# A change to a kernel

A Trainium2 kernel in raw Bass. Each change is traced through the code before it is run; then its result is given, and at the end why.

## The inputs

From the reference program:

~~~python
kernel_name = 'mk_decoder_postln_d1_seqx_r4_4ad5f7'
~~~

The reference program's inputs, by name, type and shape:

~~~text
x: float32 [16, 256, 256]
ctx_1024: float32 [16, 77, 256]
mask_BxSxS2_if1: int32 [16, 256, 77]
L0_attn_Wq: float32 [256, 1024]
L0_attn_Wk: float32 [256, 1024]
L0_attn_Wv: float32 [256, 1024]
L0_attn_Wo: float32 [1024, 256]
L0_attn_Wa: float32 [256, 16]
L0_attn_ba: float32 [16]
L0_xattn_Wq: float32 [256, 256]
L0_xattn_bq: float32 [256]
L0_xattn_Wk: float32 [256, 256]
L0_xattn_bk: float32 [256]
L0_xattn_Wv: float32 [256, 256]
L0_xattn_bv: float32 [256]
L0_xattn_Wo: float32 [256, 256]
L0_xattn_bo: float32 [256]
L0_ffn_router_w: float32 [8, 256]
L0_ffn_gate_w: float32 [8, 256, 512]
L0_ffn_gate_b: float32 [8, 512]
L0_ffn_up_w: float32 [8, 256, 512]
L0_ffn_up_b: float32 [8, 512]
L0_ffn_down_w: float32 [8, 512, 256]
L0_ffn_down_b: float32 [8, 256]
~~~

## The kernel

This version passes the check below. Parts that the changes do not touch are left out, as marked.

~~~python
from contextlib import ExitStack
import concourse.bass as bass
from concourse import mybir
F32 = mybir.dt.float32
F32R = mybir.dt.float32r
BF16 = mybir.dt.bfloat16
I32 = mybir.dt.int32
U32 = mybir.dt.uint32
ALU = mybir.AluOpType
ACT = mybir.ActivationFunctionType
AX = mybir.AxisListType
P = 128
LN_EPS = 1e-5
META = 4
class Shapes:
    def __init__(self, x, wq, ctx, gate_w):
        self.counted = []
        self.B, self.N, self.D = x.shape
        self.NB = self.N // P
        self.KC = self.D // P
        self.H = 16
        self.DH = wq.shape[1] // self.H
        self.PAIRS = self.H // 2
        self.S2 = ctx.shape[1]
        self.E, _, self.FF = gate_w.shape
    def semaphore(self, nc, name):
        self.counted.append(nc.alloc_semaphore(name))
# ... lines 28 to 32 left out
class CrossInputs:
    def __init__(self, nc, sh, ctx, ctx_in, mask, wq, bq, wk, bk, wv, bv, wo, bo, router_w):
        D, KC, NB, S2, E = sh.D, sh.KC, sh.NB, sh.S2, sh.E
        ROWS = sh.B * S2
        CB = -(-ROWS // P)
        self.sources = (ctx_in, mask, wq, bq, wk, bk, wv, bv, wo, bo, router_w)
        self.FULL, self.LEFT = ROWS // P, ROWS % P
        def sb(name, shape, dt=F32):
            return ctx.enter_context(nc.sbuf_tensor(name, shape, dt))
        self.ident = sb("ident", [P, P])
        self.w_raw = [sb(f"b_w_raw{n}", [P, KC, D]) for n in range(4)]
        self.bq_col, self.bk_col = sb("b_bq_col", [P, KC]), sb("b_bk_col", [P, KC])
        self.bv_rows, self.bo_rows = sb("b_bv_rows", [P, D]), sb("b_bo_rows", [P, D])
        self.rw_rows, self.ctx_rows = sb("b_rw_rows", [E, D]), sb("b_ctx_rows", [P, CB, D])
        self.mask_in = sb("b_mask_in", [P, NB, S2], I32)
        self.wT = [sb(f"b_wT{n}", [P, KC, D]) for n in range(4)]
        self.rwT, self.ctxT = sb("b_rwT", [P, KC, E]), sb("b_ctxT", [P, KC, ROWS])
        self.first_half, self.pair_mask = sb("b_first_half", [P, P // 32]), sb("b_pair_mask", [P, 2])
        self.bk_masked = sb("b_bk_masked", [P, 2, KC])
# ... lines 52 to 58 stand in the diff
    def turns(self):
        return 4 + 1 + self.CB // 2
    def turn(self, pe, n, bank):
        KC, ident = self.KC, self.ident
        if n < 4:
            for k in range(KC):
                for o in range(KC):
                    mm = pe.transpose(bank[:, (k * KC + o) * P:(k * KC + o + 1) * P],
                                      self.w_raw[n][:, o, k * P:(k + 1) * P], ident[:])
        elif n == 4:
            for k in range(KC):
                mm = pe.transpose(bank[:, k * self.E:(k + 1) * self.E], self.rw_rows[:, k * P:(k + 1) * P],
                                  ident[0:self.E, 0:self.E])
        else:
            for k in range(KC):
                for half in range(2):
                    j = 2 * (n - 5) + half
                    rows, first = self.block_rows(j), (2 * k + half) * P
                    mm = pe.transpose(bank[:, first:first + rows], self.ctx_rows[0:rows, j, k * P:(k + 1) * P],
                                      ident[0:rows, 0:rows])
        return mm
    def keep(self, act, n, bank):
        KC = self.KC
        if n < 4:
            return act.copy(self.wT[n][:], bank.rearrange("p (k d) -> p k d", k=KC))
        if n == 4:
            return act.copy(self.rwT[:], bank[:, 0:KC * self.E].rearrange("p (k e) -> p k e", k=KC))
# ... lines 86 to 97 stand in the diff
            for k in range(KC):
                sp.dma_start(wo_slots[:, k, :, t, :], wo_heads[:, k, :, t, :]).then_inc(loaded, 16)
# ... lines 100 to 119 stand in the diff
            return ctx.enter_context(nc.sbuf_tensor(name, shape, dt))
        def ps(name, shape, dt=F32):
            return ctx.enter_context(nc.psum_tensor(name, shape, dt))
        def sem(name):
            return sh.semaphore(nc, name)
        w_raw = [sb(f"a_w_raw{n}", [P, KC, PW]) for n in range(2)]
        w_hi = [sb(f"a_w_hi{n}", [P, KC, PW], F32R) for n in range(3)]
        w_lo = [sb(f"a_w_lo{n}", [P, KC, PW], F32R) for n in range(3)]
        wo_hi, wo_lo = sb("a_wo_hi", [P, PAIRS, D], F32R), sb("a_wo_lo", [P, PAIRS, D], F32R)
# ... lines 129 to 145 stand in the diff
        decay = [sb(f"a_decay{h}", [P, TRI]) for h in range(2)]
        probs, key_sum = sb("a_probs", [P, 2, TRI]), sb("a_key_sum", [P, 2, P])
        ln_den, rden = sb("a_ln_den", [P, N]), [sb(f"a_rden{n}", [P, N]) for n in range(2)]
        oT = [sb(f"a_oT{n}", [P, N]) for n in range(2)]
# ... lines 150 to 152 left out
        ln_var, rstd = sb("a_ln_var", [P, NB]), sb("a_rstd", [P, NB])
        eps_col, den_eps = sb("a_eps_col", [P, 1]), sb("a_den_eps", [P, 1])
# ... lines 155 to 167 stand in the diff
        small_loaded = sem("a_small_loaded")
        w_hi_done, w_lo_done = sem("a_w_hi_done"), sem("a_w_lo_done")
# ... lines 170 to 184 stand in the diff
        keys_summed, o_made, ln_done, rden_done = (
            sem("a_keys_summed"), sem("a_o_made"), sem("a_ln_done"), sem("a_rden_done"))
# ... lines 187 to 192 left out
        x1_rows = x1_dram.rearrange("b (k p) d -> b p k d", p=P)
        x1_bo_rows = x1_bo_dram.rearrange("b (k p) d -> b p k d", p=P)
# ... lines 195 to 203 stand in the diff
        def all_sequences(eng, sequence):
            for b in range(B):
# ... lines 206 to 213 left out
        def _(sp):
# ... lines 215 to 217 left out
            for n, w in enumerate((wq, wk, wv, wo)):
# ... lines 219 to 221 left out
            def load_x(b):
                sp.wait_ge(xT_made, b)
                sp.dma_start(x_in[:], x_rows[b]).then_inc(x_in_loaded, 16)
            def load_residual(b):
                sp.wait_ge(resid_done, b)
                sp.dma_start(x_res[:], x_rows[b]).then_inc(x_res_loaded, 16)
            def store_x1(b):
                sp.wait_ge(x1_ready, b + 1)
# ... lines 230 to 250 stand in the diff
            pool.memset(ident[:], 0.0).then_inc(consts_step, 1)
# ... lines 252 to 273 stand in the diff
                    pool.wait_ge(decay_exp[h], b * PAIRS + g + 1)
                    pool.sem_inc(pool_turns, 1)
                    d = decay[h][:, :].rearrange("p (t i) -> p t i", i=P)[:, 0:3:2, :]
                    pool.affine_select(out=d, in_=d, compare_op=ALU.is_ge, fill=0.0, base=0,
                                       pattern=[[0, 2], [1, P]], channel_multiplier=-1)\
                        .then_inc(decay_masked[h], 1)
            def sum_keys(b, g):
                for h in range(2):
                    pool.wait_ge(probs_done[h], b * PAIRS + g + 1)
                pool.sem_inc(pool_turns, 1)
                pool.tensor_tensor(key_sum[:], probs[:, :, P:N], probs[:, :, N:TRI], ALU.add).then_inc(keys_summed, 1)
            def low_oT(b, g):
                pool.wait_ge(oT_hi_done, b * PAIRS + g + 1)
                pool.sem_inc(pool_turns, 1)
                pool.tensor_tensor(oT_lo[g % 2][:], oT[g % 2][:], oT_hi[g % 2][:].bitcast(F32), ALU.subtract).then_inc(oT_lo_done, 1)
# ... lines 289 to 301 left out
            pool.affine_select(out=first_half[:], in_=first_half[:], compare_op=ALU.is_ge, fill=0.0, base=0,
                               pattern=[[-32, P // 32]], channel_multiplier=1).then_inc(halves_step, 1)
            pool.wait_ge(halves_step, 2)
            pool.affine_select(out=first_half[:], in_=first_half[:], compare_op=ALU.is_ge, fill=0.0, base=15,
                               pattern=[[32, P // 32]], channel_multiplier=-1).then_inc(halves_step, 1)
        @block.scalar
        def _(act):
            act.preload_act_table_set("natural_log_exp_and_others")
            def high_weights(n):
                act.wait_ge(raw_loaded[n], 16)
                act.copy(w_parts[n][0][:], raw_view(n)).then_inc(w_hi_done, 1)
            def x_hi(b):
                act.wait_ge(xT_made, b + 1)
                act.copy(xT_hi[:], ps_mix[:].rearrange("p (k n) -> p k n", k=KC)).then_inc(x_hi_done, 1)
            def exp_qk(b, g):
                act.wait_ge(qk_made, b * PAIRS + g + 1)
                act.wait_ge(qk_done, b * PAIRS + g)
                act.activation(qk_exp[:], ps_qk[:], ACT.Exp)
                act.activation(qk_relu[:], ps_qk[:], ACT.Relu).then_inc(qk_kept, 1)
            def log_decay(b):
# ... lines 322 to 354 stand in the diff
                act.wait_ge(o_made, n + 1)
                act.activation(ln_den[:], ps_o[g % 2][:, 1, :], ACT.Ln, bias=den_eps[:]).then_inc(ln_done, 1)
# ... lines 357 to 359 left out
                act.activation(rden[g % 2][:], ln_den[:], ACT.Exp, scale=-1.0).then_inc(rden_done, 1)
            def high_oT(b, g):
# ... lines 362 to 364 left out
                act.copy(oT_hi[g % 2][:], oT[g % 2][:]).then_inc(oT_hi_done, 1)
            def root(b):
                act.wait_ge(var_ready, b + 1)
                act.activation(ln_var[:], mv[:, :, 1], ACT.Ln, bias=eps_col[:]).then_inc(rstd_step, 1)
                act.wait_ge(rstd_step, 2 * b + 1)
# ... lines 370 to 384 stand in the diff
                        before, _, pair = back(b, par, g, 2)
                        high_oT(before, pair)
# ... lines 387 to 397 left out
            act.copy(wa_hi[:], wa_raw[:]).then_inc(wa_hi_done, 1)
# ... lines 399 to 401 left out
            for g in range(PAIRS):
                exp_qk(0, g)
                if g in (0, 1):
# ... lines 405 to 415 stand in the diff
            high_oT(B - 1, PAIRS - 1)
            def keep_cross(n):
                act.wait_ge(cross_turned, n + 1)
                cross.keep(act, n, banks[n % len(banks)]).then_inc(cross_kept, 1)
# ... lines 420 to 422 left out
            for n in range(EARLY_TURNS, cross.turns()):
                keep_cross(n)
        @block.vector
        def _(vec):
            def low_weights(n):
                hi, lo = w_parts[n]
                vec.wait_ge(w_hi_done, n + 1)
                vec.tensor_tensor(lo[:], raw_view(n), hi[:].bitcast(F32), ALU.subtract).then_inc(w_lo_done, 1)
            def x_lo(b):
                vec.wait_ge(x_hi_done, b + 1)
                vec.tensor_tensor(xT_lo[:], ps_mix[:].rearrange("p (k n) -> p k n", k=KC), xT_hi[:].bitcast(F32),
                                  ALU.subtract).then_inc(x_lo_done, 1)
# ... lines 435 to 456 stand in the diff
                    vec.wait_ge(s_made, (b - 1) * PAIRS + g + 1)
                vec.scalar_tensor_tensor(qk[g][:], qk_exp[:], 1.0, qk_relu[:], ALU.min, ALU.add).then_inc(qk_done, 1)
            def weigh(b, g):
                vec.wait_ge(s_made, b * PAIRS + g + 1)
                vec.wait_ge(o_made, b * PAIRS + g)
                for h in range(2):
                    vec.wait_ge(decay_masked[h], b * PAIRS + g + 1)
                    vec.tensor_tensor(probs[:, h, :], ps_s[h][:, 0:TRI], decay[h][:], ALU.mult)\
                        .then_inc(probs_done[h], 1)
            def normalise(b, g):
# ... lines 467 to 470 left out
                vec.tensor_tensor(oT[g % 2][:], ps_o[g % 2][:, 0, :], rden[g % 2][:], ALU.mult).then_inc(oT_done, 1)
            def add_residual(b):
# ... lines 473 to 475 left out
                vec.tensor_tensor(resid[:], ps_y[:], x_res[:], ALU.add).then_inc(resid_done, 1)
# ... lines 477 to 480 left out
                vec.sem_inc(vec_turns, 1)
# ... lines 482 to 484 left out
            def scale_x1(b):
                vec.wait_ge(rstd_step, 2 * b + 2)
                vec.wait_ge(x1_stored, 32 * b)
                for blk in range(NB):
                    last = vec.tensor_scalar(x1[:, blk, :], resid[:, blk, :], mv[:, blk, 0:1], rstd[:, blk:blk + 1],
                                             ALU.subtract, ALU.mult)
# ... lines 491 to 512 stand in the diff
                    if g == 4 and has(b, -1):
                        scale_x1(b - 1)
# ... lines 515 to 518 left out
            vec.tensor_tensor(wa_lo[:], wa_raw[:], wa_hi[:].bitcast(F32), ALU.subtract).then_inc(wa_lo_done, 1)
            vec.tensor_scalar(ba_shift[:], ba_col[:], DECAY_SHIFT, None, ALU.add).then_inc(wa_lo_done, 1)
# ... lines 521 to 523 left out
            vec.wait_ge(consts_ready, 1)
            for g in range(PAIRS - 1):
# ... lines 526 to 533 stand in the diff
            normalise(B - 1, PAIRS - 1)
# ... lines 535 to 537 left out
            vec.tensor_reduce(cross.pair_mask[:, 0:1], cross.first_half[:], AX.X, ALU.add).then_inc(halves_step, 1)
            vec.wait_ge(halves_step, 4)
            vec.tensor_scalar(cross.pair_mask[:, 1:2], cross.pair_mask[:, 0:1], -1.0, 1.0, ALU.mult, ALU.add).then_inc(halves_step, 1)
            vec.wait_ge(halves_step, 5)
            for side in range(2):
                vec.tensor_scalar(cross.bk_masked[:, side, :], cross.bk_col[:], cross.pair_mask[:, side:side + 1], None, ALU.mult)
        @block.tensor
        def _(pe):
            def split_product(out, pairs):
                steps = [(lh, rh, ll, rl) for (lh, ll), (rh, rl) in pairs]
                todo = [p for lh, rh, ll, rl in steps for p in ((lh, rh), (lh, rl), (ll, rh))]
                for n, (l, r) in enumerate(todo):
                    mm = pe.matmul(out, l, r, start=(n == 0), stop=(n == len(todo) - 1))
# ... lines 551 to 557 stand in the diff
                                          x_in[:, blk, k * P:(k + 1) * P], ident[:])
                mm.then_inc(xT_made, 1)
            def project_qk(b, g):
                pe.wait_ge(x_lo_done, b + 1)
                pe.wait_ge(qk_kept, b * PAIRS + g)
                cols = slice(g * P, (g + 1) * P)
                for n in range(2):
                    mm = split_product(ps_qk[:, n, :], [
                        ((w_hi[n][:, k, cols], w_lo[n][:, k, cols]), (xT_hi[:, k, :], xT_lo[:, k, :]))
                        for k in range(KC)])
# ... lines 568 to 611 stand in the diff
                    pe.wait_ge(probs_done[h], b * PAIRS + g)
                for out, j, i in ((slice(0, N), slice(0, P), slice(0, N)), (slice(N, TRI), slice(P, N), slice(P, N))):
                    for h in range(2):
                        rows = slice(h * DH, (h + 1) * DH)
                        mm = pe.matmul(ps_s[h][:, out], qk[g][rows, 1, j], qk[g][rows, 0, i], start=True, stop=True)
                mm.then_inc(s_made, 1)
            def weighted_values(b, par, g):
                n = b * PAIRS + g
                pe.wait_ge(v_done, VU * (b + 1))
                if exists(b, g, 2):
                    pe.wait_ge(oT_done, n - 1)
                for h in range(2):
                    pe.wait_ge(probs_done[h], n + 1)
                out = [ps_o[g % 2][h * DH:(h + 1) * DH, :, :] for h in range(2)]
                for j, keys, cols in ((0, slice(0, N), slice(0, N)), (1, slice(N, TRI), slice(P, N))):
                    for h in range(2):
# ... lines 628 to 637 stand in the diff
                    pe.wait_ge(resid_done, b)
                pe.wait_ge(oT_lo_done, b * PAIRS + g + 1)
                for blk in range(NB):
                    rows = slice(blk * P, (blk + 1) * P)
                    for n, (l, r) in enumerate(((oT_hi[g % 2], wo_hi), (oT_hi[g % 2], wo_lo), (oT_lo[g % 2], wo_hi))):
                        mm = pe.matmul(ps_y[:, blk, :], l[:, rows], r[:, g, :], start=(g == 0 and blk == 0 and n == 0),
                                       stop=(g == PAIRS - 1 and n == 2), skip_group_check=True)
# ... lines 645 to 651 stand in the diff
                    if exists(b, g, 1):
# ... lines 653 to 656 left out
                    if has(b, 1):
                        project_qk(b + 1, g)
                        if g == 0:
# ... lines 660 to 670 stand in the diff
            pe.wait_ge(ident_ready, 1)
# ... lines 672 to 676 left out
            for g in range(PAIRS):
                project_qk(0, g)
# ... lines 679 to 688 stand in the diff
            weighted_values(B - 1, (B - 1) % 2, PAIRS - 1)
            add_y(B - 1, PAIRS - 3)
            add_y(B - 1, PAIRS - 2)
            def turn_cross(n):
                if n >= len(banks):
                    pe.wait_ge(cross_kept, n - len(banks) + 1)
                cross.turn(pe, n, banks[n % len(banks)]).then_inc(cross_turned, 1)
            pe.wait_ge(cross.loaded, 16 * cross.N_LOADS)
# ... lines 697 to 699 left out
            for n in range(EARLY_TURNS, cross.turns()):
                turn_cross(n)
def cross_attention(nc, sh, cross, x1_dram, x1_bo_dram, mask, x2_dram, sum_dram, logits_all):
    B, N, D, H, NB, KC, S2, E = sh.B, sh.N, sh.D, sh.H, sh.NB, sh.KC, sh.S2, sh.E
    DK = D // H
    ROWS = B * S2
# ... lines 706 to 708 left out
    PAD = 80
    HH = H // 2
    TILES = P // 32
# ... lines 712 to 714 left out
    GROUPS = ((0, 4), (4, 8), (8, CHUNKS))
# ... lines 716 to 719 left out
    with ExitStack() as ctx:
        def sb(name, shape, dt=F32):
            return ctx.enter_context(nc.sbuf_tensor(name, shape, dt))
        def ps(name, shape, dt=F32):
            return ctx.enter_context(nc.psum_tensor(name, shape, dt))
        def sem(name):
            return sh.semaphore(nc, name)
        ident, pair_mask, bk_masked = cross.ident, cross.pair_mask, cross.bk_masked
        wqT, wkT, wvT, woT = cross.wT
        bq_col, bk_col, bv_rows = cross.bq_col, cross.bk_col, cross.bv_rows
# ... lines 730 to 735 left out
        mask_in = cross.mask_in
        mask_bias = [sb(f"b_mask_bias{n}", [P, NB, S2]) for n in range(2)]
        xT, qT = sb("b_xT", [P, KC, N]), sb("b_qT", [P, KC, N])
        probs = [[sb(f"b_probs{n}_{blk}", [P, H, PAD]) for blk in range(NB)] for n in range(2)]
# ... lines 740 to 750 left out
        ps_s = ps("b_ps_s", [P, TILES, 512])
# ... lines 752 to 755 left out
        mask_loaded = cross.mask_loaded
# ... lines 757 to 766 left out
        x2_stored, vec_turns = sem("b_x2_stored"), sem("b_vec_turns")
        pool_turns = sem("b_pool_turns")
        bias_ready = sem("b_bias_ready")
        xT_made, xT_kept, q_made, q_kept = sem("b_xT_made"), sem("b_xT_kept"), sem("b_q_made"), sem("b_q_kept")
        s_made, s_kept, top_done, shifted = sem("b_s_made"), sem("b_s_kept"), sem("b_top_done"), sem("b_shifted")
# ... lines 772 to 777 left out
        x1_rows = x1_dram.rearrange("b (k p) d -> b p k d", p=P)
# ... lines 779 to 783 left out
        FULL, LEFT, block_rows = cross.FULL, cross.LEFT, cross.block_rows
# ... lines 785 to 792 left out
        def has(b, ahead):
            return not isinstance(b, int) or 0 <= b + ahead < B
# ... lines 795 to 803 left out
        def _(sp):
            def load_x(b):
                if not isinstance(b, int) or b > 1:
                    sp.wait_ge(xT_made, b)
                sp.dma_start(x_in[:], x1_rows[b]).then_inc(x_in_loaded, 16)
            def load_mask(b):
                sp.wait_ge(bias_ready, b)
                sp.dma_start(mask_in[:], mask_rows[b]).then_inc(mask_loaded, 16)
            def load_residual(b):
                sp.wait_ge(y_kept, b)
                sp.dma_start(x_bo[:], x1_bo_rows[b]).then_inc(x_bo_loaded, 16)
            def load_k(b, par):
                if has(b, -2):
                    sp.wait_ge(s_made, unit(b, 0) - NB)
# ... lines 818 to 843 left out
            sp.dma_start(v_dram[0:FULL * P, :].rearrange("(j p) d -> p j d", p=P), v_rows[:, 0:FULL, :]).then_inc(v_saved, 16)
            sp.dma_start(v_dram[FULL * P:ROWS, :], v_rows[0:LEFT, FULL, :]).then_inc(v_saved, 16)
# ... lines 846 to 851 left out
            sp.wait_ge(cross.x1_stored, 32 * B)
# ... lines 853 to 866 left out
            sp.wait_ge(spare_stored, 32 * ((x2_dram.shape[0] - B * N) // P))
            sp.wait_ge(x2_stored, 32 * B)
        @block.gpsimd
        def _(pool):
            def mask_to_bias(b, par):
                pool.wait_ge(mask_loaded, 16 * (b + 1))
                if has(b, -2):
                    pool.wait_ge(s_kept, unit(b, 0) - NB)
                pool.sem_inc(pool_turns, 1)
                pool.tensor_scalar(mask_bias[par][:], mask_in[:], 0.0, MASKED, ALU.is_equal, ALU.mult).then_inc(bias_ready, 1)
            def over_keys(cols):
                return cols[:].unsqueeze(2).to_broadcast([P, H, S2])
            def shift(b, par, blk):
                pool.wait_ge(top_done, unit(b, blk) + 1)
                p = probs[par][blk][:, :, 0:S2]
                pool.tensor_tensor(p, p, over_keys(top[par][blk]), ALU.subtract).then_inc(shifted, 1)
            def weigh(b, par, blk):
                pool.wait_ge(rden_done, unit(b, blk) + 1)
                p = probs[par][blk][:, :, 0:S2]
                pool.tensor_tensor(p, p, over_keys(rden[par][blk]), ALU.mult).then_inc(p_normed, 1)
# ... lines 887 to 895 left out
            for blk in range(NB):
                pool.memset(probs[0][blk][:], 0.0).then_inc(probs_cleared, 1)
# ... lines 898 to 903 left out
            for blk in range(NB):
                pool.memset(probs[1][blk][:], 0.0).then_inc(probs_cleared, 1)
# ... lines 906 to 908 left out
        def _(act):
# ... lines 910 to 917 left out
            def keep_xT(b):
# ... lines 919 to 921 left out
                act.copy(xT[:], ps_m[:]).then_inc(xT_kept, 1)
            def keep_q(b):
                act.wait_ge(q_made, b + 1)
                if has(b, -1):
                    act.wait_ge(s_made, unit(b, 0))
# ... lines 927 to 929 left out
            def exponentials(b, par, blk):
                act.wait_ge(shifted, unit(b, blk) + 1)
                p = probs[par][blk][:, :, 0:S2]
                act.activation(p, p, ACT.Exp).then_inc(exp_done, 1)
# ... lines 934 to 942 left out
            def keep_oT(b):
# ... lines 944 to 946 left out
                act.copy(oT[:], ps_o[:]).then_inc(oT_kept, 1)
            def normalise(b):
# ... lines 949 to 951 left out
                act.activation(rstd[:], ln_var[:], ACT.Exp, scale=-0.5).then_inc(rstd_step, 1)
# ... lines 953 to 966 left out
            def keep_x2T(b):
# ... lines 968 to 970 left out
                act.copy(x2T[:], ps_m[:]).then_inc(x2T_kept, 1)
            def keep_logits(b):
                act.wait_ge(lg_made, b + 1)
                act.copy(logits_all[:, bass.ts(b, NB), :], ps_lg).then_inc(lg_kept, 1)
# ... lines 975 to 1018 left out
        def _(vec):
# ... lines 1020 to 1034 left out
            def keep_v(j):
                vec.wait_ge(vv_made, j + 1)
                rows = block_rows(j)
                vec.tensor_tensor(v_rows[0:rows, j, :], ps_t[0:rows, (j + 1) % 2, 0:D], bv_rows[0:rows, :], ALU.add).then_inc(vv_kept, 1)
# ... lines 1039 to 1273 left out
        self.ROWS = self.BIGS * self.T + self.HALVES * self.HALF
# ... lines 1275 to 1296 left out
def route_tokens(nc, sh, plan, logits, slot_col, slot_row, counts, x2_dram, expert_of, tile_table):
    E, D = sh.E, sh.D
    NBK, T, HALF, BIGS, TILES = plan.BLOCKS, plan.T, plan.HALF, plan.BIGS, plan.TILES
    with ExitStack() as ctx:
        def sb(name, shape, dt=F32):
            return ctx.enter_context(nc.sbuf_tensor(name, shape, dt))
        def sem(name):
            return sh.semaphore(nc, name)
        shifted, probs, rest = sb("r_shifted", [P, NBK, E]), sb("r_probs", [P, NBK, E]), sb("r_rest", [P, NBK, E])
# ... lines 1306 to 1315 left out
        before, ones = sb("r_before", [P, P], BF16), sb("r_ones", [P, P], BF16)
# ... lines 1317 to 1331 left out
        consts_step, consts_ready, step = sem("r_consts_step"), sem("r_consts_ready"), sem("r_step")
# ... lines 1333 to 1343 left out
        def _(pool):
# ... lines 1345 to 1357 left out
            pool.affine_select(out=before[:], in_=ones[:], compare_op=ALU.is_gt, fill=0.0, base=0,
                               pattern=[[1, P]], channel_multiplier=-1).then_inc(consts_ready, 1)
# ... lines 1360 to 1463 left out
def run_experts(nc, sh, plan, ident, x2_dram, slot_col, slot_row, counts, expert_of, tile_table, gate_w, gate_b, up_w, up_b, down_w, down_b, sum_dram):
    E, D, FF, KC = sh.E, sh.D, sh.FF, sh.KC
    T, BIGS, TILES = plan.T, plan.BIGS, plan.TILES
    blocks, first_block = plan.blocks, plan.first_block
    TB, FC = T // P, FF // P
    NBK, COLS = plan.BLOCKS, plan.COLS
    HOT = 8
    BATCHES = 2 * NBK // HOT
    with ExitStack() as ctx:
        def sb(name, shape, dt=F32):
            return ctx.enter_context(nc.sbuf_tensor(name, shape, dt))
        def ps(name, shape, dt=F32):
            return ctx.enter_context(nc.psum_tensor(name, shape, dt))
        def sem(name):
            return sh.semaphore(nc, name)
# ... lines 1479 to 1505 left out
        rows_loaded, table_turned, table_ready = sem("e_rows_loaded"), sem("e_table_turned"), sem("e_table_ready")
        where_loaded, sp_turns, pool_turns = sem("e_where_loaded"), sem("e_sp_turns"), sem("e_pool_turns")
        vec_turns = sem("e_vec_turns")
# ... lines 1509 to 1531 left out
        def has(t, ahead):
            return not isinstance(t, int) or 0 <= t + ahead < TILES
# ... lines 1534 to 1843 left out
def combine(nc, sh, plan, sum_dram, out):
    D, NBK = sh.D, plan.BLOCKS
    G = 4
    GROUPS = NBK // G
    ON_ACT = (0, 1)
    ON_VEC, ON_POOL = 2, 3
    with ExitStack() as ctx:
        def sb(name, shape, dt=F32):
            return ctx.enter_context(nc.sbuf_tensor(name, shape, dt))
        def sem(name):
            return sh.semaphore(nc, name)
        rows = [sb(f"f_rows{i}", [P, G, D]) for i in range(GROUPS)]
# ... lines 1856 to 1858 left out
        loaded = [sem(f"f_loaded{i}") for i in range(GROUPS)]
# ... lines 1860 to 1862 left out
        pool_turns, vec_turns = sem("f_pool_turns"), sem("f_vec_turns")
# ... lines 1864 to 1930 left out
def decoder_layer(nc, x, ctx_1024, mask, Wq, Wk, Wv, Wo, Wa, ba, xWq, xbq, xWk, xbk, xWv, xbv, xWo, xbo,
                  router_w, gate_w, gate_b, up_w, up_b, down_w, down_b, out):
    with ExitStack() as ctx:
        sh = Shapes(x, Wq, ctx_1024, gate_w)
        plan = Plan(sh)
        x1_dram = nc.dram_tensor("x1_rows", list(x.shape), F32).ap()
# ... lines 1937 to 1939 left out
        def sb(name, shape, dt=F32):
            return ctx.enter_context(nc.sbuf_tensor(name, shape, dt))
# ... lines 1942 to 1946 left out
        cross = CrossInputs(nc, sh, ctx, ctx_1024, mask, xWq, xbq, xWk, xbk, xWv, xbv, xWo, xbo, router_w)
# ... lines 1948 to 1972 left out
~~~

## The check

Each version is built for the chip and then run in the instruction-level simulator with its race detector on. The run must end, and the outputs must be finite and agree with the reference within bounds. A version can fail by a data race, a semaphore race, a deadlock, NaN or inf, wrong values, a read of memory that it has not written, or a refusal by the build. The simulator fills memory that was never written with NaN and refuses most reads of bytes that still belong to an earlier tile.

## Change 1, to the kernel above

~~~diff
--- before.py
+++ after.py
@@ -52,7 +52,9 @@
         self.x_first = sb("b_x_first", [P, NB, D])
         self.x1_stored, self.first_loaded = nc.alloc_semaphore("a_x1_stored"), nc.alloc_semaphore("b_first_loaded")
         self.loaded, self.mask_loaded = nc.alloc_semaphore("b_loaded"), nc.alloc_semaphore("b_mask_loaded")
-        self.N_LOADS = 3 + KC * KC + 1 + 2 + 2 + 2
+        self.bias_loaded = nc.alloc_semaphore("b_bias_loaded")
+        self.N_LOADS = 3 + KC * KC + 1 + 2 + 2
+        self.LOAD_PARTS = 3
         self.KC, self.D, self.E, self.ROWS, self.CB = KC, D, E, ROWS, CB
     def block_rows(self, j):
         return P if j < self.FULL else self.LEFT
@@ -86,12 +88,22 @@
         first = 2 * (n - 5) * P
         rows = P + self.block_rows(2 * (n - 5) + 1)
         return act.copy(self.ctxT[:, :, first:first + rows], bank.rearrange("p (k n) -> p k n", k=KC)[:, :, 0:rows])
-    def load(self, sp):
+    def load(self, sp, part):
         ctx_in, mask, wq, bq, wk, bk, wv, bv, wo, bo, router_w = self.sources
         KC, D, FULL, LEFT, loaded = self.KC, self.D, self.FULL, self.LEFT, self.loaded
         STRIPS = P // 32
-        for n, w in enumerate((wq, wk, wv)):
-            sp.dma_start(self.w_raw[n][:], w.rearrange("(k p) n -> p k n", p=P)).then_inc(loaded, 16)
+        if part == 0:
+            for rows, b_in in ((self.bv_rows, bv), (self.bo_rows, bo)):
+                sp.dma_start(rows[:], b_in.rearrange("(a n) -> a n", a=1).to_broadcast([P, D])).then_inc(self.bias_loaded, 16)
+            for n, w in enumerate((wq, wk, wv)):
+                sp.dma_start(self.w_raw[n][:], w.rearrange("(k p) n -> p k n", p=P)).then_inc(loaded, 16)
+            return
+        if part == 1:
+            ctx_flat = ctx_in.rearrange("b s d -> (b s) d")
+            sp.dma_start(self.ctx_rows[:, 0:FULL, :], ctx_flat[0:FULL * P, :].rearrange("(j p) d -> p j d", p=P)).then_inc(loaded, 16)
+            sp.dma_start(self.ctx_rows[0:LEFT, FULL, :], ctx_flat[FULL * P:self.ROWS, :]).then_inc(loaded, 16)
+            sp.dma_start(self.mask_in[:], mask.rearrange("b (k p) s -> b p k s", p=P)[0]).then_inc(self.mask_loaded, 16)
+            return
         wo_slots = self.w_raw[3][:].rearrange("p k (r t x) -> p k r t x", r=STRIPS, t=KC)
         wo_heads = wo.rearrange("(k p) (t r x) -> p k r t x", p=P, t=KC, r=STRIPS)
         for t in range(KC):
@@ -100,20 +112,14 @@
         sp.dma_start(self.rw_rows[:], router_w).then_inc(loaded, 16)
         for col, b_in in ((self.bq_col, bq), (self.bk_col, bk)):
             sp.dma_start(col[:], b_in.rearrange("(k p) -> p k", p=P), allow_slow_non_contiguous=True).then_inc(loaded, 16)
-        for rows, b_in in ((self.bv_rows, bv), (self.bo_rows, bo)):
-            sp.dma_start(rows[:], b_in.rearrange("(a n) -> a n", a=1).to_broadcast([P, D])).then_inc(loaded, 16)
-        ctx_flat = ctx_in.rearrange("b s d -> (b s) d")
-        sp.dma_start(self.ctx_rows[:, 0:FULL, :], ctx_flat[0:FULL * P, :].rearrange("(j p) d -> p j d", p=P)).then_inc(loaded, 16)
-        sp.dma_start(self.ctx_rows[0:LEFT, FULL, :], ctx_flat[FULL * P:self.ROWS, :]).then_inc(loaded, 16)
-        sp.dma_start(self.mask_in[:], mask.rearrange("b (k p) s -> b p k s", p=P)[0]).then_inc(self.mask_loaded, 16)
 def linear_attention(nc, sh, cross, x, wq, wk, wv, wo, wa, ba, x1_dram, x1_bo_dram):
     B, N, D, H, DH, NB, KC, PAIRS = sh.B, sh.N, sh.D, sh.H, sh.DH, sh.NB, sh.KC, sh.PAIRS
     PW = H * DH
     HALF = PW // 2
     HEADS_HALF = HALF // DH
     VU = 2 * NB
-    CP = 3 * H
     TRI = N + P
+    ROWS_AHEAD = 4
     DECAY_SHIFT, EPS, Z_FLOOR = 2.0, 1e-6, -80.0
     with ExitStack() as ctx:
         def sb(name, shape, dt=F32):
@@ -129,17 +135,15 @@
         wa_raw = sb("a_wa_raw", [P, KC, H])
         wa_hi, wa_lo = sb("a_wa_hi", [P, KC, H], F32R), sb("a_wa_lo", [P, KC, H], F32R)
         ba_col, ba_shift = sb("a_ba_col", [H, 1]), sb("a_ba_shift", [H, 1])
-        ident, ident_bf = cross.ident, sb("a_ident_bf", [P, P], BF16)
-        ones, upto = sb("a_ones", [P, P]), sb("a_upto", [P, P])
-        pick_head = sb("a_pick_head", [CP, H, P], BF16)
+        ident = cross.ident
+        ones, scan_ones = sb("a_ones", [P, DH]), sb("a_scan_ones", [H, N])
         x_in, x_res = sb("a_x_in", [P, NB, D]), sb("a_x_res", [P, NB, D])
         xT_hi, xT_lo = sb("a_xT_hi", [P, KC, N], F32R), sb("a_xT_lo", [P, KC, N], F32R)
         z_sb, z_exp, decT = sb("a_z", [H, N]), sb("a_z_exp", [H, N]), sb("a_decT", [H, N])
-        dec = sb("a_dec", [P, NB, H])
-        c_next, c_now = sb("a_c_next", [P, NB, H]), sb("a_c_now", [P, NB, H])
-        c_rest = sb("a_c_rest", [P, NB, H])
-        c_parts = sb("a_c_parts", [P, NB, 3, H], BF16)
-        cT_next, cT_now = sb("a_cT_next", [CP, N], BF16), sb("a_cT_now", [CP, N], BF16)
+        cT = sb("a_cT", [H, N])
+        c_col = [sb(f"a_c_col{n}", [P, NB, H]) for n in range(2)]
+        c_rows = [sb(f"a_c_rows{n}", [P, 2, N]) for n in range(ROWS_AHEAD)]
+        c_dram = nc.dram_tensor("a_c_scratch", [B, H, N], F32).ap()
         qk_exp, qk_relu = sb("a_qk_exp", [P, 2, N]), sb("a_qk_relu", [P, 2, N])
         qk = [sb(f"a_qk{g}", [P, 2, N]) for g in range(PAIRS)]
         values = [sb(f"a_values{n}", [P, NB, H, DH]) for n in range(2)]
@@ -155,13 +159,12 @@
         x1, x1_bo = sb("a_x1", [P, NB, D]), sb("a_x1_bo", [P, NB, D])
         ps_mix = ps("a_ps_mix", [P, 512])
         ps_qk = ps("a_ps_qk", [P, 2, N])
-        ps_c = ps("a_ps_c", [P, 2, N])
+        ps_zc = ps("a_ps_zc", [P, 512])
         ps_s = [ps(f"a_ps_s{h}", [P, 512]) for h in range(2)]
         ps_o = [ps(f"a_ps_o{n}", [P, 2, N]) for n in range(2)]
         ps_y = ps("a_ps_y", [P, NB, D])
-        c_view = ps_mix[:, 0:NB * H].rearrange("p (b h) -> p b h", b=NB)
-        cT_view = ps_mix[:, :].bitcast(BF16)
-        zT_view = ps_mix[0:H, 0:N]
+        c_view = ps_zc[:, N:N + NB * H].rearrange("p (b h) -> p b h", b=NB)
+        zT_view = ps_zc[0:H, 0:N]
         ident_ready, consts_ready = sem("a_ident_ready"), sem("a_consts_ready")
         consts_step = sem("a_consts_step")
         raw_loaded = [sem(f"a_raw_loaded{n}") for n in range(4)]
@@ -170,15 +173,15 @@
         wa_hi_done, wa_lo_done = sem("a_wa_hi_done"), sem("a_wa_lo_done")
         x_in_loaded, x_res_loaded, x1_stored = sem("a_x_in_loaded"), sem("a_x_res_loaded"), cross.x1_stored
         cross_turned, cross_kept, halves_step = sem("a_cross_turned"), sem("a_cross_kept"), sem("a_halves_step")
-        pool_turns, vec_turns, pe_turns = sem("a_pool_turns"), sem("a_vec_turns"), sem("a_pe_turns")
+        pool_turns, vec_turns = sem("a_pool_turns"), sem("a_vec_turns")
         xT_made, x_hi_done, x_lo_done = sem("a_xT_made"), sem("a_x_hi_done"), sem("a_x_lo_done")
         z_made, z_kept, z_exp_done, dec_done = sem("a_z_made"), sem("a_z_kept"), sem("a_z_exp_done"), sem("a_dec_done")
-        dec_turned, dec_kept = sem("a_dec_turned"), sem("a_dec_kept")
-        c_made, c_step, c_split = sem("a_c_made"), sem("a_c_step"), sem("a_c_split")
-        cT_made, cT_kept, c_switched = sem("a_cT_made"), sem("a_cT_kept"), sem("a_c_switched")
+        c_summed, c_stored = sem("a_c_summed"), sem("a_c_stored")
+        c_turned, c_kept = sem("a_c_turned"), sem("a_c_kept")
+        rows_loaded = [sem(f"a_rows_loaded{n}") for n in range(ROWS_AHEAD)]
         qk_made, qk_kept, qk_done = sem("a_qk_made"), sem("a_qk_kept"), sem("a_qk_done")
         v_made, v_done = sem("a_v_made"), sem("a_v_done")
-        c_spread, s_made = sem("a_c_spread"), sem("a_s_made")
+        s_made = sem("a_s_made")
         decay_exp = [sem(f"a_decay_exp{h}") for h in range(2)]
         decay_masked = [sem(f"a_decay_masked{h}") for h in range(2)]
         probs_done = [sem(f"a_probs_done{h}") for h in range(2)]
@@ -195,9 +198,9 @@
         def raw_view(n):
             return w_raw[n % 2][:] if n < 3 else w_raw[n % 2][:].rearrange("p k (g n) -> p (k g) n", n=D)
         w_parts = [(w_hi[n], w_lo[n]) for n in range(3)] + [(wo_hi, wo_lo)]
-        flat_qk, flat_c = (t[:].rearrange("p a n -> p (a n)") for t in (ps_qk, ps_c))
+        flat_qk = ps_qk[:].rearrange("p a n -> p (a n)")
         flat_o = [t[:].rearrange("p a n -> p (a n)") for t in ps_o]
-        banks = [ps_mix[:], flat_qk, flat_c, ps_s[0][:], ps_s[1][:], flat_o[0], flat_o[1]]
+        banks = [ps_mix[:], flat_qk, ps_zc[:], ps_s[0][:], ps_s[1][:], flat_o[0], flat_o[1]]
         EARLY_TURNS = 4
         def has(b, ahead):
             return not isinstance(b, int) or 0 <= b + ahead < B
@@ -230,21 +233,46 @@
                 sp.dma_start(x1_rows[b], x1[:]).then_inc(x1_stored, 16)
                 sp.wait_ge(x1_bo_ready, b + 1)
                 sp.dma_start(x1_bo_rows[b], x1_bo[:]).then_inc(x1_stored, 16)
+            def store_c(b):
+                sp.wait_ge(c_summed, b + 1)
+                sp.dma_start(c_dram[b], cT[:]).then_inc(c_stored, 16)
+            def spread_c(b, g):
+                n = b * PAIRS + g
+                if g == 0:
+                    sp.wait_ge(c_stored, 16 * (b + 1))
+                if n >= ROWS_AHEAD:
+                    sp.wait_ge(decay_exp[1], n - ROWS_AHEAD + 1)
+                two_rows = c_dram[b, 2 * g:2 * g + 2, :].rearrange("(a h) n -> a (h n)", a=1)
+                sp.dma_start(c_rows[n % ROWS_AHEAD][:].rearrange("p h n -> p (h n)"), two_rows.to_broadcast([P, 2 * N]))\
+                    .then_inc(rows_loaded[n % ROWS_AHEAD], 16)
             def sequence(b):
-                load_x(b + 2)
-                load_residual(b)
-                store_x1(b - 1)
+                for g in range(PAIRS):
+                    ahead = b * PAIRS + g + ROWS_AHEAD - 1
+                    if g and ahead < B * PAIRS:
+                        spread_c(ahead // PAIRS, ahead % PAIRS)
+                    if g == 0:
+                        if b + 2 < B:
+                            load_x(b + 2)
+                        if ahead < B * PAIRS:
+                            spread_c(ahead // PAIRS, ahead % PAIRS)
+                    if g == 1 and b < cross.LOAD_PARTS:
+                        cross.load(sp, b)
+                    if g == 3 and b + 1 < B:
+                        load_residual(b + 1)
+                    if g == 4 and b + 1 < B:
+                        store_c(b + 1)
+                    if g == 6 and b >= 1:
+                        store_x1(b - 1)
+                    if (b, g) == (cross.LOAD_PARTS, 7):
+                        sp.wait_ge(x1_stored, 32)
+                        sp.dma_start(cross.x_first[:], x1_rows[0]).then_inc(cross.first_loaded, 16)
             load_x(1)
             load_residual(0)
-            load_x(2)
-            cross.load(sp)
-            with sp.Fori(1, B - 2) as b:
+            store_c(0)
+            for g in range(ROWS_AHEAD - 1):
+                spread_c(0, g)
+            for b in range(B):
                 sequence(b)
-            sp.wait_ge(x1_stored, 32)
-            sp.dma_start(cross.x_first[:], x1_rows[0]).then_inc(cross.first_loaded, 16)
-            for b in (B - 2, B - 1):
-                load_residual(b)
-                store_x1(b - 1)
             store_x1(B - 1)
         @block.gpsimd
         def _(pool):
@@ -252,22 +280,10 @@
             pool.wait_ge(consts_step, 1)
             pool.affine_select(out=ident[:], in_=ident[:], compare_op=ALU.not_equal, fill=1.0, base=0,
                                pattern=[[-1, P]], channel_multiplier=1).then_inc(ident_ready, 1)
-            pool.memset(ident_bf[:], 0.0).then_inc(consts_step, 1)
             pool.memset(ones[:], 1.0).then_inc(consts_step, 1)
-            pool.memset(pick_head[:], 0.0).then_inc(consts_step, 1)
+            pool.memset(scan_ones[:], 1.0).then_inc(consts_step, 1)
             pool.memset(eps_col[:], LN_EPS).then_inc(consts_step, 1)
-            pool.wait_ge(consts_step, 5)
-            pool.affine_select(out=ident_bf[:], in_=ident_bf[:], compare_op=ALU.not_equal, fill=1.0, base=0,
-                               pattern=[[-1, P]], channel_multiplier=1).then_inc(consts_step, 1)
-            pool.affine_select(out=upto[:], in_=ones[:], compare_op=ALU.is_ge, fill=0.0, base=0,
-                               pattern=[[1, P]], channel_multiplier=-1).then_inc(consts_step, 1)
-            for part in range(3):
-                if part:
-                    pool.wait_ge(consts_step, 7 + part)
-                pool.affine_select(out=pick_head[:], in_=pick_head[:], compare_op=ALU.not_equal, fill=1.0,
-                                   base=-H * part, pattern=[[-1, H], [0, P]], channel_multiplier=1)\
-                    .then_inc(consts_step, 1)
-            pool.wait_ge(consts_step, 10)
+            pool.wait_ge(consts_step, 4)
             pool.memset(den_eps[:], EPS).then_inc(consts_ready, 1)
             def mask_decay(b, g):
                 for h in range(2):
@@ -322,33 +338,25 @@
                 act.wait_ge(z_kept, b + 1)
                 act.activation(z_exp[:], z_sb[:], ACT.Exp, scale=-1.0).then_inc(z_exp_done, 1)
                 act.wait_ge(z_exp_done, b + 1)
+                act.wait_ge(c_summed, b)
                 act.activation(decT[:], z_exp[:], ACT.Ln, bias=1.0).then_inc(dec_done, 1)
-            def keep_cT(b):
-                act.wait_ge(cT_made, b + 1)
-                act.wait_ge(c_switched, 2 * b)
-                act.copy(cT_next[:], cT_view[0:CP, 0:N]).then_inc(cT_kept, 1)
             def keep_v(b, par, half, blk):
                 act.wait_ge(v_made, b * VU + half * NB + blk + 1)
                 if not isinstance(b, int) or b >= 2:
                     act.wait_ge(o_made, (b - 1) * PAIRS)
                 act.copy(values[par][:, blk, half * HEADS_HALF:(half + 1) * HEADS_HALF, :],
                          ps_mix[:].rearrange("p (h d) -> p h d", d=DH)).then_inc(v_done, 1)
-            def switch_c(b):
-                act.wait_ge(cT_kept, b + 1)
-                act.wait_ge(c_split, b + 1)
-                act.wait_ge(c_spread, b * PAIRS)
-                act.wait_ge(decay_exp[1], b * PAIRS)
-                act.copy(cT_now[:], cT_next[:]).then_inc(c_switched, 1)
-                act.copy(c_now[:], c_next[:]).then_inc(c_switched, 1)
-                act.wait_ge(c_switched, 2 * b + 2)
-            def exp_decay(b, g):
-                act.wait_ge(c_spread, b * PAIRS + g + 1)
+            def exp_decay(b, par, g):
+                n = b * PAIRS + g
+                rows, c_now = c_rows[n % ROWS_AHEAD], c_col[par]
+                act.wait_ge(c_kept, b + 1)
+                act.wait_ge(rows_loaded[n % ROWS_AHEAD], 16 * (n // ROWS_AHEAD + 1))
                 for h in range(2):
-                    act.wait_ge(probs_done[h], b * PAIRS + g)
+                    act.wait_ge(probs_done[h], n)
                     head = 2 * g + h
-                    act.activation(decay[h][:, 0:N], ps_c[:, h, :], ACT.Exp,
+                    act.activation(decay[h][:, 0:N], rows[:, h, :], ACT.Exp,
                                    bias=c_now[:, 0, head:head + 1], scale=-1.0)
-                    act.activation(decay[h][:, N:TRI], ps_c[:, h, P:N], ACT.Exp,
+                    act.activation(decay[h][:, N:TRI], rows[:, h, P:N], ACT.Exp,
                                    bias=c_now[:, 1, head:head + 1], scale=-1.0).then_inc(decay_exp[h], 1)
             def invert_den(b, g):
                 n = b * PAIRS + g
@@ -370,15 +378,12 @@
                 act.activation(rstd[:], ln_var[:], ACT.Exp, scale=-0.5).then_inc(rstd_step, 1)
             def sequence(b, par):
                 for g in range(PAIRS):
-                    exp_decay(b, g)
-                    if g == 3 and has(b, 1):
+                    exp_decay(b, par, g)
+                    if g == 2 and has(b, 1):
                         log_decay(b + 1)
                     if g == 3 and has(b, -1):
                         root(b - 1)
                     if has(b, 1):
-                        if g == PAIRS - 1:
-                            keep_cT(b + 1)
-                            switch_c(b + 1)
                         if g in (1, 2):
                             keep_v(b + 1, 1 - par, g - 1, 0)
                     if exists(b, g, 2):
@@ -405,11 +410,9 @@
                     high_weights(2 + g)
                 if 1 <= g <= VU:
                     keep_v(0, 0, (g - 1) // NB, (g - 1) % NB)
-                if g == VU + 1:
+                if g == 2:
                     log_decay(0)
-            keep_cT(0)
             x_hi(1)
-            switch_c(0)
             all_sequences(act, sequence)
             high_oT(B - 1, PAIRS - 2)
             invert_den(B - 1, PAIRS - 1)
@@ -435,22 +438,16 @@
             def keep_z(b):
                 vec.wait_ge(z_made, b + 1)
                 vec.tensor_scalar(z_sb[:], zT_view, ba_shift[:, 0:1], Z_FLOOR, ALU.add, ALU.max).then_inc(z_kept, 1)
-            def keep_dec(b):
-                vec.wait_ge(dec_turned, b + 1)
-                vec.tensor_copy(dec[:], c_view).then_inc(dec_kept, 1)
-            def split_c(b):
-                vec.wait_ge(c_made, b + 1)
-                vec.wait_ge(c_switched, 2 * b)
-                vec.wait_ge(cT_made, b)
-                vec.tensor_copy(c_next[:], c_view).then_inc(c_step, 1)
-                vec.tensor_copy(c_parts[:, :, 0, :], c_view).then_inc(c_step, 1)
-                vec.wait_ge(c_step, 4 * b + 2)
-                vec.tensor_tensor(c_rest[:], c_next[:], c_parts[:, :, 0, :], ALU.subtract).then_inc(c_step, 1)
-                vec.wait_ge(c_step, 4 * b + 3)
-                vec.tensor_copy(c_parts[:, :, 1, :], c_rest[:]).then_inc(c_step, 1)
-                vec.wait_ge(c_step, 4 * b + 4)
-                vec.tensor_tensor(c_parts[:, :, 2, :], c_rest[:], c_parts[:, :, 1, :], ALU.subtract)\
-                    .then_inc(c_split, 1)
+            def sum_decay(b):
+                vec.wait_ge(dec_done, b + 1)
+                vec.wait_ge(c_turned, b)
+                vec.wait_ge(c_stored, 16 * b)
+                vec.tensor_tensor_scan(cT[:], scan_ones[:], decT[:], 0.0, ALU.mult, ALU.add).then_inc(c_summed, 1)
+            def keep_c(b, par):
+                vec.wait_ge(c_turned, b + 1)
+                if b >= 2:
+                    vec.wait_ge(decay_exp[1], (b - 1) * PAIRS)
+                vec.tensor_copy(c_col[par][:], c_view).then_inc(c_kept, 1)
             def finish_qk(b, g):
                 vec.wait_ge(qk_kept, b * PAIRS + g + 1)
                 if not isinstance(b, int) or b:
@@ -491,22 +488,22 @@
                 last.then_inc(x1_ready, 1)
                 vec.wait_ge(x1_ready, b + 1)
                 if isinstance(b, int) and b == 0:
-                    vec.wait_ge(cross.loaded, 16 * cross.N_LOADS)
+                    vec.wait_ge(cross.bias_loaded, 32)
                 vec.tensor_tensor(x1_bo[:], x1[:], cross.bo_rows[:].unsqueeze(1).to_broadcast([P, NB, D]), ALU.add)\
                     .then_inc(x1_bo_ready, 1)
             def sequence(b, par):
                 for g in range(PAIRS):
                     if g == 1 and has(b, 1):
                         keep_z(b + 1)
-                    if g == 6 and has(b, 1):
-                        split_c(b + 1)
+                    if g == 4 and has(b, 1):
+                        sum_decay(b + 1)
+                    if g == 7 and has(b, 1):
+                        keep_c(b + 1, 1 - par)
                     if exists(b, g, 2):
                         before, _, pair = back(b, par, g, 2)
                         normalise(before, pair)
                     if g == 0 or has(b, 1):
                         finish_qk(*projected_before(b, g))
-                    if g == 5 and has(b, 1):
-                        keep_dec(b + 1)
                     weigh(b, g)
                     if g == 2 and has(b, -1):
                         add_residual(b - 1)
@@ -526,8 +523,10 @@
                 finish_qk(0, g)
                 if g in (0, 1):
                     low_weights(2 + g)
-            keep_dec(0)
-            split_c(0)
+                if g == 2:
+                    sum_decay(0)
+                if g == 5:
+                    keep_c(0, 0)
             x_lo(1)
             all_sequences(vec, sequence)
             normalise(B - 1, PAIRS - 2)
@@ -551,7 +550,7 @@
                 return mm
             def turn_x(b):
                 pe.wait_ge(x_in_loaded, 16 * (b + 1))
-                pe.wait_ge(cT_kept, b)
+                pe.wait_ge(v_done, VU * b)
                 for k in range(KC):
                     for blk in range(NB):
                         mm = pe.transpose(ps_mix[:, k * N + blk * P:k * N + (blk + 1) * P],
@@ -568,44 +567,22 @@
                 mm.then_inc(qk_made, 1)
             def project_z(b):
                 pe.wait_ge(x_lo_done, b + 1)
+                pe.wait_ge(c_kept, b)
                 split_product(zT_view, [((wa_hi[:, k, :], wa_lo[:, k, :]), (xT_hi[:, k, :], xT_lo[:, k, :]))
                                         for k in range(KC)]).then_inc(z_made, 1)
-            def turn_dec(b):
-                pe.wait_ge(dec_done, b + 1)
-                pe.wait_ge(v_done, VU * (b + 1))
-                pe.sem_inc(pe_turns, 1)
+            def turn_c(b):
+                pe.wait_ge(c_summed, b + 1)
                 for blk in range(NB):
-                    mm = pe.transpose(c_view[:, blk, :], decT[:, blk * P:(blk + 1) * P], ident[0:H, 0:H])
-                mm.then_inc(dec_turned, 1)
-            def sum_decay(b):
-                pe.wait_ge(dec_kept, b + 1)
-                pe.matmul(c_view[:, 0, :], upto[:], dec[:, 0, :], start=True, stop=True)
-                for blk in range(1, NB):
-                    for j in range(blk):
-                        pe.matmul(c_view[:, blk, :], ones[:], dec[:, j, :], start=(j == 0), stop=False)
-                    mm = pe.matmul(c_view[:, blk, :], upto[:], dec[:, blk, :], start=False, stop=True)
-                mm.then_inc(c_made, 1)
-            def turn_c(b):
-                pe.wait_ge(c_split, b + 1)
-                pe.sem_inc(pe_turns, 1)
-                for blk in range(NB):
-                    mm = pe.transpose(cT_view[0:CP, blk * P:(blk + 1) * P],
-                                      c_parts[:, blk, :, :].rearrange("p t h -> p (t h)"), ident_bf[:])
-                mm.then_inc(cT_made, 1)
+                    mm = pe.transpose(c_view[:, blk, :], cT[:, blk * P:(blk + 1) * P], ident[0:H, 0:H])
+                mm.then_inc(c_turned, 1)
             def project_v(b, half, blk):
                 if (half, blk) == (0, 0):
-                    pe.wait_ge(z_kept, b + 1)
+                    pe.wait_ge(x_lo_done, b + 1)
                 pe.wait_ge(v_done, VU * b + half * NB + blk)
                 rows, cols = slice(blk * P, (blk + 1) * P), slice(half * HALF, (half + 1) * HALF)
                 split_product(ps_mix[:], [
                     ((xT_hi[:, k, rows], xT_lo[:, k, rows]), (w_hi[2][:, k, cols], w_lo[2][:, k, cols]))
                     for k in range(KC)]).then_inc(v_made, 1)
-            def spread_c(b, g):
-                pe.wait_ge(c_switched, 2 * b + 2)
-                pe.wait_ge(decay_exp[1], b * PAIRS + g)
-                for h in range(2):
-                    mm = pe.matmul(ps_c[:, h, :], pick_head[:, 2 * g + h, :], cT_now[:], start=True, stop=True)
-                mm.then_inc(c_spread, 1)
             def score(b, g):
                 pe.wait_ge(qk_done, b * PAIRS + g + 1)
                 for h in range(2):
@@ -628,10 +605,10 @@
                         pe.matmul(out[h][:, 0, cols], values[par][:, j, 2 * g + h, :], probs[:, h, keys],
                                   start=(j == 0), stop=(j == 1), skip_group_check=True)
                 for h in range(2):
-                    pe.matmul(out[h][:, 1, 0:P], ones[:, 0:DH], probs[:, h, 0:P], start=True, stop=True)
+                    pe.matmul(out[h][:, 1, 0:P], ones[:], probs[:, h, 0:P], start=True, stop=True)
                 pe.wait_ge(keys_summed, n + 1)
                 for h in range(2):
-                    mm = pe.matmul(out[h][:, 1, P:N], ones[:, 0:DH], key_sum[:, h, :], start=True, stop=True)
+                    mm = pe.matmul(out[h][:, 1, P:N], ones[:], key_sum[:, h, :], start=True, stop=True)
                 mm.then_inc(o_made, 1)
             def add_y(b, g):
                 if g == 0:
@@ -645,7 +622,6 @@
                 mm.then_inc(y_added, 1)
             def sequence(b, par):
                 for g in range(PAIRS):
-                    spread_c(b, g)
                     score(b, g)
                     if has(b, 1) and g in (1, 2):
                         project_v(b + 1, g - 1, 0)
@@ -660,11 +636,7 @@
                             project_z(b + 1)
                         if g in (1, 2):
                             project_v(b + 1, g - 1, 1)
-                        if g == 4:
-                            turn_dec(b + 1)
                         if g == 5:
-                            sum_decay(b + 1)
-                        if g == 6:
                             turn_c(b + 1)
                 if has(b, 2):
                     turn_x(b + 2)
@@ -679,10 +651,8 @@
                 if 1 <= g <= VU:
                     pe.wait_ge(w_lo_done, 3)
                     project_v(0, (g - 1) // NB, (g - 1) % NB)
-                if g == VU + 2:
-                    turn_dec(0)
-            sum_decay(0)
-            turn_c(0)
+                if g == VU:
+                    turn_c(0)
             turn_x(1)
             pe.wait_ge(w_lo_done, 4)
             all_sequences(pe, sequence)
~~~

### Trace

1. The hunks in order.
 - CrossInputs: `bias_loaded` is new, `N_LOADS` drops by 2, and `LOAD_PARTS = 3`.
 - `load(sp, part)`: split in three; the bias rows count on `bias_loaded`.
 - Constants: `CP` goes and `ROWS_AHEAD = 4` comes.
 - SBUF: `ident_bf`, `upto`, `pick_head`, `dec`, `c_next`, `c_now`, `c_parts` and `cT_*` go. `scan_ones`, `cT`, `c_col[2]`, `c_rows[4]` and DRAM `c_dram` come, and `ones` shrinks to [P, DH].
 - PSUM: `ps_c` becomes `ps_zc`, holding `zT_view` (columns 0:N) and `c_view` (from N).
 - Semaphores: `c_summed`, `c_stored`, `c_turned`, `c_kept` and `rows_loaded[4]` replace the old c chain.
 - `banks`: `ps_zc` takes the old place.
 - SP: `store_c`, `spread_c`, and a rewritten `sequence` with per-g work, unrolled over b.
 - Pool: four counted constants.
 - ACT: `exp_decay` reads `c_rows`; `keep_cT` and `switch_c` go; `log_decay` moves.
 - Vector: `sum_decay` scans, `keep_c` copies; the x1_bo wait changes.
 - PE: `turn_c` transposes `cT`; `spread_c`, `turn_dec` and the sum matmuls go; waits of `turn_x`, `project_z` and `project_v` change.

2. Sizes. `ps_y` [P, NB, D] and `xT` views over 512 columns give N = D = 256 and NB = KC = 2. H = 16 gives PAIRS = 8. Two heads fill 128 partitions, so DH = 64 and VU = 4. PSUM tensors are mix, qk, zc, two s, two o and y: 8 banks, as before. SBUF adds 8 KiB of `c_rows` and about 2.3 KiB for the scan operands and `c_col`, and drops 4 KiB of `pick_head` plus about 3 KiB of others. The growth is small.

3. Constants. The increments of `consts_step` are ident, ones, scan_ones and eps_col: four, matching `pool.wait_ge(consts_step, 4)`. Vector waits `consts_ready` before its opening loop, so the scan reads written ones. PE reads `ones` after `qk_done`, which the Vector queue raises after that wait. Closed.

4. Cross loads. Can `bias_loaded` reach 32 early? Only two DMAs raise it, so 32 is the full count. In `N_LOADS`, 3 + 4 + 1 + 2 + 2 = 12. DMAs on `loaded` are three weights, four wo pieces (KC·KC), one router, two columns and two ctx pieces: 12. Closed.

5. Bank `ps_zc`. `turn_c(b)` waits `c_summed` b+1, which follows `dec_done`, which follows `z_kept` b+1, so zT is read before c_view is written. `project_z(b)` waits `c_kept` b, so `keep_c(b-1)` has read. No two engines meet in that bank during the attention.

6. `cT` and `decT`. The scan waits `c_turned` b and `c_stored` 16b, so both readers of the previous `cT` are finished. `decT` is rewritten after `c_summed` b. The scan has SBUF operands of 16 partitions, all fp32. `c_col[par]` is rewritten after `decay_exp[1]` (b-1)·8, the last reader two sequences back. Closed.

7. `ps_mix`. `turn_x(b)` waits `v_done` 4b, the last evacuation of the earlier values. `project_v(b,0,0)` waits `x_lo_done` b+1, after which both readers of the turned x have finished. Closed.

8. Opening loops. PE at g = 4 runs `turn_c(0)` and needs `c_summed` 1. Vector makes it at g = 2, after ACT's `log_decay(0)` at g = 2. ACT there has needed `qk_done` 2 and `v_made` 2, both available: PE's `project_v(0,0,1)` follows `project_qk(0,2)`, which needs `qk_kept` 2. Vector's `keep_c(0,0)` at g = 5 finds `c_turned` 1 coming from PE at g = 4. No cycle here.

9. SP before the loop: `load_x(1)`, `load_residual(0)` (wait 0), `store_c(0)` (`c_summed` 1), then `spread_c(0,0..2)` into slots 0, 1, 2. `spread_c(0,0)` waits `c_stored` 16, so the DRAM rows have landed. Each slot has its own semaphore and at most one load in flight, because reuse waits `decay_exp[1]` at n-3.

10. SP in b = 0.
 - g = 0: `load_x(2)` waits `xT_made` 2, which PE's `turn_x(1)` gives before its sequences. Then ahead = 3: `spread_c(0,3)`, slot 3, raising `rows_loaded[3]` to 16.
 - g = 1: ahead = 4, waits `decay_exp[1]` 1, slot 0; then load part 0.
 - g = 2: ahead = 5, waits `decay_exp[1]` 2.
 - g = 3: ahead = 6, waits `decay_exp[1]` 3, slot 2. Then `if g == 3 and b + 1 < B: load_residual(b + 1)`, whose first line with b = 1 is `sp.wait_ge(resid_done, 1)`.

11. Who raises `resid_done` to 1 while SP stands there? The increment is in `add_residual(0)`: `vec.tensor_tensor(resid[:], ps_y[:], x_res[:], ALU.add).then_inc(resid_done, 1)`. Vector calls it at `if g == 2 and has(b, -1): add_residual(b - 1)`, so in sequence b = 1, g = 2. In b = 0, `has(0, -1)` is false.

12. Can Vector get that far? It must pass `weigh(0, 7)`, which waits `decay_masked[h]` 8. Pool's eighth masking waits `decay_exp[h]` 8. ACT's `exp_decay(0, par, 7)` has n = 7 and waits `rows_loaded[3]` ≥ 16·(7//4 + 1) = 32. Only `spread_c(0,3)` and `spread_c(0,7)` have raised that semaphore by then. `spread_c(0,7)` has ahead = 7 = 0·8 + g + 3, so g = 4 of b = 0, which SP issues after the blocked wait. `rows_loaded[3]` stays at 16.

13. Is there slack elsewhere? ACT reaches n = 6, whose rows were issued at g = 3, and stops at n = 7. Vector stops at `weigh(0,7)`, and the queues behind them starve. The cycle is SP `resid_done` 1 → Vector `add_residual(0)` → `weigh(0,7)` → Pool → ACT `exp_decay(0,7)` → `rows_loaded[3]` 32 → SP. In the old code SP reached `load_residual(1)` with no later SP work needed by the decay path, since PE spread c from SBUF. The feed through SP is what turns this wait into a cycle.

14. Remaining places, briefly. `store_c(b+1)` at g = 4 waits `c_summed` b+2, which Vector makes at its g = 4, while rows up to n = 7 of that sequence are already issued. That wait is sound alone. `store_x1(b-1)` at g = 6 follows Vector's `scale_x1(b-1)` at g = 4, also sound. The cross x_first load comes after `x1_stored` 32 from the first two stores.

15. Weighing. No race, unwritten read or refused operand appeared on the path up to n = 6 of the first sequence. The cycle in steps 10 to 12 is met on every schedule, in the first sequence, and rests on printed lines. The forecast is a hang, with SP waiting on `resid_done` and ACT on `rows_loaded[3]`.

Verdict before the run: it deadlocks (chance of passing: 3 in 100).

### Result

The version deadlocked.

~~~text
DeadlockException: Deadlock detected!
simulate(): machine quiescent with 8 timeline(s) still parked — deadlock:
  Core 0: PL waits for ACT, ACT waits for SP, SP waits for DVE, DVE waits for PL.
  The program has branches, so an instruction said to be still to come may never run.
  Core 0: PL is stuck at I-602 (EventSemaphore, just before kernel.py:293): a_decay_exp0 (Sem145) is 7 and must be >= 8. ACT I-2390 (Activation, kernel.py:359) would add 1, but comes 2 instructions after I-2388, where ACT is stuck; 120 more instructions would add to it.
  Core 0: ACT is stuck at I-2388 (EventSemaphore, just before kernel.py:357): a_rows_loaded3 (Sem138) is 16 and must be >= 32. SP I-88 (DMACopy, kernel.py:246) would add 16, but comes 1 instruction after I-86, where SP is stuck; 30 more instructions would add to it.
  Core 0: SP is stuck at I-86 (DMACopy, kernel.py:230): a_resid_done (Sem159) is 0 and must be >= 1. DVE I-5313 (TensorTensor, kernel.py:473) would add 1, but comes 26 instructions after I-5267, where DVE is stuck; 15 more instructions would add to it.
  Core 0: DVE is stuck at I-5267 (TensorTensor, kernel.py:461): a_decay_masked0 (Sem147) is 7 and must be >= 8. PL I-603 (TensorScalarAffineSelect, kernel.py:293) would add 1, but comes 1 instruction after I-602, where PL is stuck; 120 more instructions would add to it.
  Core 0: PE is stuck at I-7645 (EventSemaphore, just before kernel.py:593): a_probs_done0 (Sem149) is 7 and must be >= 8. DVE I-5267 (TensorTensor, kernel.py:461
~~~

## Trying a fix

Steps 10 to 12 found this cycle: SP's `a_resid_done` is 0 and needs 1, ACT's `a_rows_loaded3` is 16 and needs 32, PL's `a_decay_exp0` and DVE's `a_decay_masked0` are 7 and need 8. The residual load sits one sequence too early in SP's queue.

~~~diff
--- before.py
+++ after.py
@@ -258,6 +258,6 @@
                     if g == 1 and b < cross.LOAD_PARTS:
                         cross.load(sp, b)
-                    if g == 3 and b + 1 < B:
-                        load_residual(b + 1)
+                    if g == 3 and b >= 1:
+                        load_residual(b)
                     if g == 4 and b + 1 < B:
                         store_c(b + 1)
~~~

At g = 3 of sequence b, SP has issued rows through n = 8b + 6. `add_residual(b - 1)` needs only `weigh(b, 2)`, so `resid_done` can reach b. Each residual is still loaded once, ahead of `add_residual(b)` in sequence b + 1. The waits of `store_c` and `store_x1` look sound by the same count. The remaining risk is a race in later sequences or in the cross phase, which the hang hid; a pass is likelier. Chance of passing: 83 in 100.

The patched version passed the check.

The pass confirms that SP can take the residual wait at g = 3 of sequence b without closing a cycle; the patched version was not run on a chip. The patch cures the fault. `resid_done` b is raised only at Vector's g = 2 of that sequence. By the count of rows, an earlier g of the same sequence would also serve (not run): the row for `weigh(b, 2)` is issued at g = 7 of sequence b - 1. The try's sentence that `add_residual(b - 1)` needs only `weigh(b, 2)` holds for the rows alone: its instruction also reads `ps_y` and `x_res`, and lines 473 to 475, which stand before it, are left out.

## Why change 1 failed

A queue stopped at a wait issues nothing behind it, so the producer of that count may need nothing that the queue has still to issue. The rule comes from the code and the message. Before the change PE spread the rows from SBUF, so SP's wait for `resid_done` 1 held back nothing that its producer needed. A chip would hang too (not run). The Trainium skill's page on debugging hangs lists unsatisfiable semaphore waits as a cause.

The trace in hindsight. The forecast of a hang was right, and steps 10 to 12 decided it. One sentence of step 12 is false: "Only `spread_c(0,3)` and `spread_c(0,7)` have raised that semaphore by then". `spread_c(0,3)` alone has raised it, as the same step's later "stays at 16" says. The version was built before it ran, so its buffers fit; the message does not print the byte counts of step 2. The pass of the patched version bears out step 14 on the waits of `store_c` and `store_x1`.

To carry over. When an in-order queue takes over feeding per-step data, check every wait on that queue: its producer must be reachable without anything that the same queue issues after that wait.
